# A change to a kernel

A Trainium2 kernel in Tile. Each change is traced through the code before it is run; then its result is given, and at the end why.

## The inputs

From the reference program:

~~~python
kernel_name = 'mk_gnn_preln_d1_gnn_r8_719f78'
~~~

The reference program's inputs, by name, type and shape:

~~~text
x: float32 [12500, 128]
src: int32 [212500]
dst: int32 [212500]
edge_attr_128: float32 [212500, 128]
edge_weight1: float32 [212500, 1]
L0_gnn_Wq: float32 [128, 128]
L0_gnn_bq: float32 [128]
L0_gnn_Wk: float32 [128, 128]
L0_gnn_bk: float32 [128]
L0_gnn_Wv: float32 [128, 128]
L0_gnn_bv: float32 [128]
L0_gnn_Wo: float32 [128, 128]
L0_gnn_bo: float32 [128]
L0_gnn_lam: float32 []
~~~

## The kernel

This version passes the check below. Parts that the changes do not touch are left out, as marked.

~~~python
from contextlib import ExitStack
import concourse.bass as bass
import concourse.tile as tile
from concourse import mybir
from concourse._compat import with_exitstack
F32 = mybir.dt.float32
BF = mybir.dt.bfloat16
I32 = mybir.dt.int32
AF = mybir.ActivationFunctionType
ALU = mybir.AluOpType
AX = mybir.AxisListType
PSUM = bass.MemoryType.PSUM
# ... lines 13 to 20 left out
def general_path(ctx: ExitStack, tc: tile.TileContext, x, src, dst, edge_attr,
                              edge_weight, Wq, bq, Wk, bk, Wv, bv, Wo, bo, lam, out):
    nc = tc.nc
    N, F = x.shape
    E = src.shape[0]
    P = 128
    NH = -(-N // P)
    NREST = N - (NH - 1) * P
    NPART, NFIN = 14, 7
# ... lines 30 to 32 left out
    B = 4
# ... lines 34 to 40 left out
    consts = ctx.enter_context(tc.tile_pool(name="consts", bufs=1))
# ... lines 42 to 45 left out
    jp = consts.tile([P, P], I32, name="jp")
    nc.gpsimd.iota(jp, pattern=[[1, P]], base=0, channel_multiplier=-1)
    ident = consts.tile([P, P], F32, name="ident")
    nc.vector.tensor_scalar(ident, jp, 0.0, None, op0=ALU.is_equal)
# ... lines 50 to 52 left out
    nc.vector.tensor_scalar(ident_hi, ident, float(P), None, op0=ALU.mult)
# ... lines 54 to 58 left out
    nc.gpsimd.iota(slots, pattern=[[1, P]], base=0, channel_multiplier=0,
                   allow_small_or_imprecise_dtypes=True)
# ... lines 61 to 69 left out
    def node_rows(t, lo, hi):
        return t[lo * P:hi * P, :].rearrange("(h p) f -> p h f", p=P)
    nc.vector.memset(x_sb[:, NH - 1, :], 0.0)
    for lo in range(0, NH, NPART):
        hi = min(lo + NPART, NH - 1)
        nc.sync.dma_start(x_sb[:, lo:hi, :], node_rows(x, lo, hi))
# ... lines 76 to 87 left out
    with tc.tile_pool(name="wload", bufs=2) as wload, \
            tc.tile_pool(name="wps", bufs=2, space=PSUM) as wps:
        for w, to in ((Wq, wqv[:, 0, :]), (Wv, wqv[:, 1, :]), (Wk, wk), (Wo, wo)):
# ... lines 91 to 99 left out
    src_i = edges.tile([P, J + 1], I32, name="src_i")
    dst_i = edges.tile([P, J + 1], I32, name="dst_i")
# ... lines 102 to 105 left out
    with tc.tile_pool(name="prep", bufs=1) as prep:
        nc.vector.memset(dst_i[:, J:], 0)
        per_edge(dst, dst_i)
        part = prep.tile([P, J + 1], I32, name="part")
# ... lines 110 to 112 left out
        part = prep.tile([P, J + 1], I32, name="part2")
# ... lines 114 to 116 left out
        weight = prep.tile([P, J + 1], F32, name="weight")
        nc.vector.memset(weight[:, J:], 1.0)
        per_edge(edge_weight.rearrange("e o -> (e o)"), weight)
        lam_sb = prep.tile([P, 1], F32, name="lam_sb")
        nc.sync.dma_start(lam_sb, lam[None, :].to_broadcast([P, 1]))
        nc.gpsimd.tensor_tensor(att, weight, lam_sb.to_broadcast([P, J + 1]), op=ALU.pow)
        blank = prep.tile([P, C * R], F32, name="blank")
# ... lines 124 to 126 left out
    def one_hots(pool, j, nb, p):
        oh_lo = pool.tile([P, B, P], BF, name="oh_lo")
        oh_hi = pool.tile([P, B, NH], BF, name="oh_hi")
        for b in range(nb):
            nc.vector.tensor_scalar(oh_lo[:p, b, :], slots[:p, :], lo_b[:p, j + b:j + b + 1], None,
                                    op0=ALU.is_equal)
            nc.vector.tensor_scalar(oh_hi[:p, b, :], slots[:p, :NH], hi_b[:p, j + b:j + b + 1], None,
                                    op0=ALU.is_equal)
        return oh_lo, oh_hi
    with tc.tile_pool(name="node", bufs=2) as node, \
            tc.tile_pool(name="node_ps", bufs=2, space=PSUM) as node_ps, \
            tc.tile_pool(name="hist", bufs=4) as hist, \
            tc.tile_pool(name="hist_ps", bufs=1, space=PSUM) as hist_ps:
        for lo in range(0, NH, NPART):
            mean = node.tile([P, NPART, 2], F32, name="mean")
            inv = node.tile([P, NPART, 1], F32, name="inv")
            for i in range(NPART):
                stats = node.tile([P, 6], F32, name="stats", bufs=4)
                nc.vector.bn_stats(stats, x_sb[:, lo + i, :])
                nc.vector.bn_aggr(mean[:, i, :], stats)
            nc.scalar.activation(inv, mean[:, :, 1:2], AF.Sqrt, bias=eps)
            nc.vector.reciprocal(inv, inv)
            q_sb = node.tile([P, NPART, F], F32, name="q_sb")
            for i in range(NPART):
                h = node.tile([P, F], F32, name="h", bufs=3)
                nc.vector.tensor_scalar(h, x_sb[:, lo + i, :], mean[:, i, 0:1], inv[:, i, :],
                                        op0=ALU.subtract, op1=ALU.mult)
                h_ps = node_ps.tile([P, P], F32, name="h_ps")
                nc.tensor.transpose(h_ps, h, ident)
                hT = node.tile([P, P], F32, name="hT", bufs=3)
                nc.scalar.activation(hT, h_ps, AF.Relu)
                qv_ps = node_ps.tile([P, 2, F], F32, name="qv_ps")
# ... lines 159 to 176 left out
        before = hist.tile([P, 1], F32, name="before", bufs=1)
        nc.vector.tensor_copy(before, before_ps)
        nc.vector.tensor_scalar(end, upto, before, None, op0=ALU.add)
        nc.vector.tensor_sub(start, end, degree)
    def to_rows(pool, at, shape, name):
        p = shape[0]
        a = pool.tile([P] + shape[1:], I32, name=name + "_a")
        b = pool.tile([P] + shape[1:], I32, name=name + "_b")
        c = pool.tile([P] + shape[1:], I32, name=name + "_c")
        nc.vector.tensor_scalar(a[:p], at, P - 1, 4, op0=ALU.bitwise_and, op1=ALU.logical_shift_left)
        nc.vector.tensor_scalar(b[:p], at, 7, C - 1, op0=ALU.logical_shift_right, op1=ALU.bitwise_and)
        nc.vector.tensor_scalar(c[:p], at, 11, 11, op0=ALU.logical_shift_right,
# ... lines 189 to 192 left out
    with tc.tile_pool(name="work", bufs=3) as work, \
            tc.tile_pool(name="tables", bufs=3) as tables, \
            tc.tile_pool(name="edge_ps", bufs=1, space=PSUM) as edge_ps:
        whole = edge_attr[:J * P, :].rearrange("(p j) f -> p j f", p=P)
        table = start
        for j, nb, p in groups:
# ... lines 199 to 213 left out
            for b in range(nb):
# ... lines 215 to 217 left out
                nc.tensor.matmul(same_ps[:p, b, :p], lo_b[:p, j + b:j + b + 1].to_broadcast([p, p]),
                                 ident_b[:p, :p], start=True, stop=False)
                nc.tensor.matmul(same_ps[:p, b, :p], hi_b[:p, j + b:j + b + 1].to_broadcast([p, p]),
# ... lines 221 to 225 left out
            at = work.tile([P, 2, B], F32, name="at")
            for b in range(nb):
# ... lines 228 to 231 left out
                nc.vector.scalar_tensor_tensor(same[:p, :p], same_ps[:p, b, :p],
                                               dst_f[:p, j + b:j + b + 1], earlier[:p, :p],
                                               op0=ALU.is_equal, op1=ALU.mult,
                                               accum_out=at[:p, 0, b:b + 1])
            for b in range(nb):
                own = work.tile([P, NH], F32, name="own", bufs=2)
                nc.vector.scalar_tensor_tensor(own[:p], slots[:p, :NH], hi_b[:p, j + b:j + b + 1],
                                               first_ps[:p, b, :], op0=ALU.is_equal, op1=ALU.mult,
                                               accum_out=at[:p, 1, b:b + 1])
            place = work.tile([P, B], I32, name="place")
            nc.vector.tensor_add(place[:p, :nb], at[:p, 0, :nb], at[:p, 1, :nb])
# ... lines 243 to 253 left out
            nc.vector.tensor_mul(prod[:p, :nb, 0:2, :], qq[:p, :nb, :, :],
                                 k_ps[:p, :nb, None, :].to_broadcast([p, nb, 2, F]))
# ... lines 256 to 261 left out
            nc.scalar.copy(line[:p, :nb, DST:],
                           dst_f[:p, j:j + nb, None].to_broadcast([p, nb, R - DST]))
# ... lines 264 to 270 left out
    W = 512
    NB = W // P
    lists = ordered.rearrange("(g s e c) r -> s e g (c r)", g=4, s=NS, e=P)
    kept = states.rearrange("(g s e c) r -> s e g c r", g=4, s=NS, e=P)
    with tc.tile_pool(name="scan", bufs=2) as scan, \
            tc.tile_pool(name="scan_ps", bufs=2, space=PSUM) as scan_ps, \
            tc.tile_pool(name="back_ps", bufs=2, space=PSUM) as back_ps:
        last_d, last_m, last_den, last_num = None, None, None, None
        for s in range(NS):
            ls = scan.tile([P, 4, C, R], F32, name="ls", bufs=3)
            nc.sync.dma_start(ls.rearrange("p g c r -> p g (c r)"), lists[s])
            for c0 in range(0, C, NB):
# ... lines 283 to 285 left out
                for to, lo, n in ((logit, 0, R), (weight, ATT, 1), (node_id, DST, 1)):
                    nc.gpsimd.tensor_copy(
                        to.rearrange("p c (g r) -> p g c r", g=4),
                        ls[:, :, c0:c0 + NB, lo:lo + n].to_broadcast([P, 4, NB, R]))
                l_ps = scan_ps.tile([P, W], F32, name="l_ps")
                a_ps = scan_ps.tile([P, W], F32, name="a_ps")
                d_ps = scan_ps.tile([P, W], F32, name="d_ps")
# ... lines 293 to 297 left out
                d = scan.tile([P, W + 1], F32, name="d")
                m = scan.tile([P, W + 1], F32, name="m")
# ... lines 300 to 306 left out
                cut = scan.tile([P, W], F32, name="cut")
                nc.vector.tensor_tensor(cut, d[:, 1:], d[:, :W], op=ALU.not_equal)
                far = scan.tile([P, W], F32, name="far")
                nc.scalar.mul(far, cut, -FAR)
                nc.vector.tensor_tensor_scan(m[:, 1:], far, l_ps, m[:, 0:1], op0=ALU.add, op1=ALU.max)
                fall = scan.tile([P, W], F32, name="fall")
                nc.gpsimd.tensor_tensor(fall, m[:, :W], far, op=ALU.add)
                nc.gpsimd.tensor_tensor(fall, fall, m[:, 1:], op=ALU.subtract)
                keep = scan.tile([P, W], F32, name="keep")
                nc.scalar.activation(keep, fall, AF.Exp, scale=SCALE)
                e = scan.tile([P, W], F32, name="e")
                nc.vector.tensor_sub(e, l_ps, m[:, 1:])
                nc.scalar.activation(e, e, AF.Exp, scale=SCALE)
                ew = scan.tile([P, W], F32, name="ew")
                nc.vector.tensor_mul(ew, e, a_ps)
                den = scan.tile([P, W], F32, name="den")
                num = scan.tile([P, W], F32, name="num")
                nc.vector.tensor_tensor_scan(den, keep, e, 0.0 if last_den is None else last_den,
                                             op0=ALU.mult, op1=ALU.add)
                nc.vector.tensor_tensor_scan(num, keep, ew, 0.0 if last_num is None else last_num,
                                             op0=ALU.mult, op1=ALU.add)
                last_d, last_m = d[:, W:], m[:, W:]
                last_den, last_num = den[:, W - 1:], num[:, W - 1:]
                ts = scan.tile([P, 4, NB, 3, R], F32, name="ts", bufs=3)
                for i, t in enumerate((m[:, 1:], den, num)):
# ... lines 332 to 338 left out
    with tc.tile_pool(name="ends", bufs=1) as ends, \
            tc.tile_pool(name="fin", bufs=2) as fin, \
            tc.tile_pool(name="fin_ps", bufs=2, space=PSUM) as fin_ps:
        valid = ends.tile([P, 4, NH], F32, name="valid")
        pen = ends.tile([P, 4, NH], F32, name="pen")
        spot = ends.tile([P, 4, NH], I32, name="spot")
        some = ends.tile([P, NH], F32, name="some")
        nc.vector.tensor_scalar(some, degree, 0.0, None, op0=ALU.is_gt)
        for g in range(4):
# ... lines 348 to 352 left out
            nc.vector.scalar_tensor_tensor(spot[:, g, :], e_g, -1.0, valid[:, g, :], op0=ALU.add,
                                           op1=ALU.mult)
        nc.vector.tensor_scalar(pen, valid, -1.0, FAR, op0=ALU.add, op1=ALU.mult)
        rows = to_rows(ends, spot, [P, 4, NH], "rows")
        for lo in range(0, NH, NFIN):
# ... lines 358 to 365 left out
            for g in range(4):
                m_g = st[:, :, g, 0:LOG]
                nc.vector.tensor_add(m_g, m_g,
                                     pen[:, g, part, None].to_broadcast([P, NFIN, LOG]))
# ... lines 370 to 374 left out
            for g in range(4):
                w_g = fin.tile([P, NFIN, LOG], F32, name="w_g")
                nc.vector.tensor_sub(w_g, st[:, :, g, 0:LOG], top)
                nc.scalar.activation(w_g, w_g, AF.Exp, scale=SCALE)
# ... lines 379 to 391 left out
            nc.vector.tensor_mul(score, score,
                                 some[:, part, None].to_broadcast([P, NFIN, HEADS]))
            h = fin.tile([P, NFIN, F], F32, name="h")
            nc.vector.tensor_mul(h.rearrange("p n (h d) -> p (n h) d", d=DIM),
                                 v_sb[:, part, :].rearrange("p n (h d) -> p (n h) d", d=DIM),
                                 score.rearrange("p n h -> p (n h)")[:, :, None]
                                 .to_broadcast([P, NFIN * HEADS, DIM]))
            y = fin.tile([P, NFIN, F], F32, name="y")
            for i in range(0, NFIN, B):
# ... lines 401 to 412 left out
                nc.vector.scalar_tensor_tensor(o[:, :nb], o[:, :nb], SLOPE, o[:, :nb], op0=ALU.mult,
                                               op1=ALU.max)
                nc.vector.tensor_add(y[:, i:i + nb], o[:, :nb], x_sb[:, lo + i:lo + i + nb, :])
            hi = min(lo + NFIN, NH - 1)
            nc.sync.dma_start(node_rows(out, lo, hi), y[:, :hi - lo, :])
# ... lines 418 to 420 left out
def ordered_path(ctx: ExitStack, tc: tile.TileContext, flag, x, src, dst, edge_attr, edge_weight,
                 Wq, bq, Wk, bk, Wv, bv, Wo, bo, lam, out):
    nc = tc.nc
    N, F = x.shape
    E = src.shape[0]
    P = 128
    NI = -(-N // P)
    NP = P * NI
    BE, JN = 512, 4
    NB = -(-E // BE)
    S = 5
    T = (NB + S - 1) // S
    G = T - 1
    RB = 4
    RW = NB // RB
    RC = RB * BE
    EL = E - (NB - 1) * BE
    assert S * G + 1 == NB and NB % RB == 0 and EL % JN == 0
    W = 42
    K3 = 3 * W
# ... lines 441 to 443 left out
    NU, CU = NI // 2, 7
    CH = 2 * CU
# ... lines 446 to 454 left out
        of = parts_of(u)
# ... lines 456 to 464 left out
    def pin(inst):
        engine = str(inst.ins.engine)
        if engine in pinned:
            tc.add_manual_dep(inst.ins, pinned[engine], mybir.DependencyInfo(
                mybir.DependencyClass.NoSync, mybir.DependencyReason.DATA), reason="in order")
        pinned[engine] = inst.ins.name
        return inst
    consts = ctx.enter_context(tc.tile_pool(name="consts", bufs=1))
    jp = consts.tile([P, P], I32, name="jp")
    pin(nc.gpsimd.iota(jp, pattern=[[1, P]], base=0, channel_multiplier=-1))
    ident = consts.tile([P, P], F32, name="ident")
    pin(nc.vector.tensor_scalar(ident, jp, 0.0, None, op0=ALU.is_equal))
    eps = consts.tile([P, 1], F32, name="eps")
    pin(nc.vector.memset(eps, EPS))
    root = consts.tile([P, 1], F32, name="root")
    pin(nc.scalar.activation(root, eps, AF.Sqrt))
    third = consts.tile([P, 1], F32, name="third")
    att_t = consts.tile([P, NB, JN], F32, name="att_t")
    threes = att_t.rearrange("p b j -> p (b j)")[:, :W]
    pin(nc.gpsimd.iota(threes, pattern=[[3, W]], base=0, channel_multiplier=-1,
                   allow_small_or_imprecise_dtypes=True))
    nc.vector.tensor_scalar(threes, threes, 0.0, None, op0=ALU.is_le)
    nc.vector.tensor_reduce(third, threes, AX.X, ALU.add)
    before = consts.tile([P, 1], F32, name="before")
    nc.vector.tensor_scalar(before, third, -1.0, None, op0=ALU.mult)
    ones3 = consts.tile([3, P], BF, name="ones3")
    nc.vector.memset(ones3, 1.0)
    wq, wv, wk, wo = [consts.tile([P, F], F32, name=n) for n in ("wq", "wv", "wk", "wo")]
    b3 = consts.tile([3, 3, F], BF, name="b3")
    bv3, bk3, bo3 = [b3[:, i, None, :].to_broadcast([3, JN, F]) for i in range(3)]
    bq_all = consts.tile([P, F], F32, name="bq_all")
    inv = consts.tile([P, NI], F32, name="inv")
    shift = consts.tile([P, NI], F32, name="shift")
    blank = jp.bitcast(F32)[:, :2 * 2 * H3]
    nc.vector.memset(blank, 0.0)
    src_i = consts.tile([P, NB, JN], I32, name="src_i")
    K4 = 1 + S * JN
    shows = consts.tile([K4, JN, S, W], BF, name="shows")
    ends_t = [consts.tile([K4, P], BF, name=f"ends_t{i}") for i in range(2)]
    for to in ends_t:
        nc.vector.memset(to[0:1, :], 1.0)
# ... lines 506 to 512 stand in the diff
    firsts = ends_ab.rearrange("p n i c -> p (n i c)")[:, :FIRST * JN * F].rearrange(
        "p (g j f) -> g p j f", g=FIRST, j=JN)
    end = S * G
    edges = ctx.enter_context(ExitStack())
    gath = edges.enter_context(tc.tile_pool(name="gath", bufs=QQ))
    load = edges.enter_context(tc.tile_pool(name="load", bufs=2))
    def rows_in(to, t, q):
        top, cut = (RW - 1) * RC, 96
        pin(q.dma_start(to[0:cut, :], t[:cut * RC].rearrange("(r c) -> r c", c=RC)))
        pin(q.dma_start(to[cut:RW - 1, :], t[cut * RC:top].rearrange("(r c) -> r c", c=RC)))
        pin(q.dma_start(to[RW - 1:RW, :E - top], t[None, top:E]))
    qqs, st, eas, behind, base_v = {}, {}, {}, {}, {}
    def block_rows(t):
        lo = t if t < G else t - 1
        return lo, slice(0, S * G) if t < G else slice(1, S * G + 1)
    def fetch(t):
        if t >= T:
            return
        at, part = block_rows(t)
        relb = None
        if t < G:
            relb = load.tile([K3, S, BE], BF, name="relb")
            pin(nc.sync.dma_start(relb, rel_d[part].rearrange("(s b) e -> s b e", b=G)
                                  [None, :, at, :].to_broadcast([K3, S, BE])))
        far = load.tile([R, BE + 1], BF, name="far", bufs=4)
        lo = t * BE
        of = bass.AP(far_d.tensor, far_d.offset + lo, [[G * BE, S], [0, H3], [1, BE + 1]])
# ... lines 540 to 544 left out
    def fetch_rows(t, of=range(S)):
# ... lines 546 to 558 left out
    raw = {}
    def gather(g):
        if g < end:
            qq = firsts[g] if g < FIRST else gath.tile([P, JN, F], F32, name="qq")
            s, t = g % S, g // S
            for j in range(JN):
                of, at = (x, raw["i"][t]) if g < RAW else (q_table, src_i)
                rows = pin(nc.gpsimd.indirect_dma_start(
                    out=qq[:, j, :], out_offset=None, in_=of,
                    in_offset=bass.IndirectOffsetOnAxis(
                        ap=at[:, s, j:j + 1] if g < RAW else at[:, s * G + t, j:j + 1], axis=0)))
                if (g - LOOK, j) in behind:
                    tc.add_manual_dep(rows.ins, behind[g - LOOK, j], mybir.DependencyInfo(
                        mybir.DependencyClass.Sync, mybir.DependencyReason.SCHED_ONLY),
                        reason="close behind the products")
            qqs[g] = qq
    few = {}
    def fetch_few():
        few["i"] = consts.tile([EL, 2], I32, name="few_i")
        for i, t in enumerate((src, dst)):
# ... lines 579 to 588 left out
        return t[lo * 2 * P:(lo + n) * 2 * P, :].rearrange("(u p k) c -> p u (k c)", p=P, k=2)
    def nodes_in(to, lo, n, q):
        to = to.rearrange("p (u k) f -> p u (k f)", k=2)
        full = min(lo + n, NU - 1) - lo
        if full < n:
            pin(nc.gpsimd.memset(to[96:, full:, :], 0.0))
            pin(q.dma_start(to[:LAST, full, :],
                            x[(NU - 1) * 2 * P:, :].rearrange("(p k) f -> p (k f)", k=2)))
        pin(q.dma_start(to[:, :full, :], units(x, lo, full, F)))
    with tc.tile_pool(name="prep", bufs=1) as prep, \
            tc.tile_pool(name="node", bufs=2) as node, \
            tc.tile_pool(name="prep_ps", bufs=2, space=PSUM) as prep_ps, \
            tc.tile_pool(name="node_ps", bufs=3, space=PSUM) as node_ps:
        lam_sb = prep.tile([RW, 1], F32, name="lam_sb")
        pin(nc.sync.dma_start(lam_sb, lam[None, :].to_broadcast([RW, 1])))
        w_in = prep.tile([P, 4, F], F32, name="w_in")
        pin(nc.sync.dma_start(w_in[:, 0, :], Wq))
        raw["i"] = []
        for t in range(RT):
            at = prep.tile([P, S, JN], I32, name=f"raw_i{t}")
            pin((nc.sync if t == 0 else nc.scalar).dma_start(
                at, src[:end * BE].rearrange("(s b p j) -> p s b j", s=S, b=G, p=P)[:, :, t, :]))
            raw["i"].append(at)
        tail = E - (RW - 1) * RC
        src_r = prep.tile([RW, RC], I32, name="src_r", tag="step")
# ... lines 614 to 620 stand in the diff
        LOADS = [0, 2, 4] + list(range(CU, NU + 1, CU))
        for lo, hi in zip(LOADS, LOADS[1:]):
            nodes_in(xq[:, 2 * lo:2 * hi, :], lo, hi - lo, nc.sync)
            if lo == 0:
                pin(nc.sync.dma_start(bq_all, bq[None, :].to_broadcast([P, F])))
        rows_in(src_r, src, nc.sync)
        rows_in(weight, edge_weight.rearrange("e o -> (e o)"), nc.sync)
        rows_in(dst_r[:, 1:RC + 1], dst, nc.sync)
        pin(nc.sync.dma_start(dst_r[1:, 0:1], dst[RC - 1:(RW - 1) * RC:RC, None]))
        pin(nc.sync.dma_start(dst_r[:RW - 1, RC + 1:], dst[RC:(RW - 1) * RC + 1:RC, None]))
        b_row = prep.tile([1, 3, F], F32, name="b_row")
        for i, b in enumerate((bv, bk, bo)):
            pin(nc.sync.dma_start(b_row[:, i, :], b[None, :]))
        nc.vector.memset(bases, 0)
        nc.vector.memset(tops, 0)
        nc.vector.memset(heads, N)
        for s in range(S):
            at = s * G * BE
            pin(nc.sync.dma_start(bases[:, :, s:s + 1], dst[None, at:at + G * BE + 1:BE, None]))
            n = min(T, (E - at - HEAD) // BE + 1)
            pin(nc.sync.dma_start(heads[:, :n, s:s + 1],
                                  dst[None, at + HEAD - 1:at + (n - 1) * BE + HEAD:BE, None]))
            n = min(T, (E - at) // BE)
            pin(nc.sync.dma_start(tops[:, :n, s:s + 1],
                                  dst[None, at + BE - 1:at + (n - 1) * BE + BE:BE, None]))
        pin(nc.sync.dma_start(tops[:, T - 1:, S - 1:S], dst[None, E - 1:E, None]))
        for i, w in enumerate((Wv, Wk, Wo)):
            pin(nc.scalar.dma_start(w_in[:, i + 1, :], w))
# ... lines 649 to 666 stand in the diff
                t_ps = prep_ps.tile([P, JN, RW], F32, name="t_ps")
                for j in range(JN):
                    pin(nc.tensor.transpose(t_ps[:, j, :], cols[:, a, j, :], ident[:RW, :RW]))
                pin(nc.vector.tensor_copy(to[:, a:NB:RB, :], t_ps.rearrange("p j r -> p r j")))
        dst_f = dst_r.bitcast(F32)
        src_f = src_r.bitcast(F32)
        rel = dst_f[:, 1:RC + 1]
        got = {}
        def of_tile():
            return prep.tile([P, RC], BF, name="of", tag="of", bufs=2)[:RW]
        def edges_0():
            pin(nc.gpsimd.tensor_copy(src_f, src_r))
            pin(nc.gpsimd.tensor_copy(dst_f, dst_r))
        def edges_1():
            step = got["step"] = prep.tile([RW, RC + 1], F32, name="step", tag="step")
            pin(nc.gpsimd.tensor_sub(step, dst_f[:, 1:], dst_f[:, :RC + 1]))
        def edges_3():
            base_c = prep.tile([RW, RB], F32, name="base_c")
            pin(nc.vector.tensor_copy(base_c, dst_f[:, 1:RC + 1:BE]))
            rel_b = got["rel_b"] = of_tile().rearrange("r (a e) -> r a e", a=RB)
            for a in range(RB):
                pin(nc.vector.tensor_scalar(
                    rel_b[:, a].rearrange("r (j p) -> r j p", j=JN),
                    rel[:, a * BE:(a + 1) * BE].rearrange("r (p j) -> r j p", j=JN),
                    base_c[:, a:a + 1], 1.0, op0=ALU.subtract, op1=ALU.add))
        def cuts():
            of = got["cuts"] = of_tile()
            pin(nc.scalar.activation(of, got["step"][:, :RC], AF.Copy, scale=-FAR))
        def edges_4():
            pin(nc.sync.dma_start(far_d[:NB * BE].rearrange("(r c) -> r c", c=RC), got["cuts"]))
            pin(nc.sync.dma_start(far_d[None, NB * BE:], got["cuts"][0:1, 0:JN]))
            pin(nc.sync.dma_start(rel_d.rearrange("(r a) e -> r a e", a=RB), got["rel_b"]))
        def edges_5():
            bad = got["bad"] = prep.tile([RW, 1], F32, name="bad")
            pin(nc.vector.tensor_reduce(bad, got["step"][:, :RC], AX.X, ALU.min))
        def turn_w(i, to):
            w_ps = prep_ps.tile([P, F], F32, name="t_ps")
            pin(nc.tensor.transpose(w_ps, w_in[:, i, :], ident))
            pin(nc.scalar.copy(to, w_ps))
        def turn_ws():
            for i, to in ((1, wv), (2, wk), (3, wo)):
# ... lines 708 to 714 stand in the diff
            pin(nc.vector.tensor_sub(terms[:, 2], rest, terms[:, 1]))
            for i in range(3):
                pin(nc.sync.dma_start(b3[i:i + 1], terms[:, i]))
        def statistics(rows, *to):
            n = len(rows)
# ... lines 720 to 725 stand in the diff
            pin(nc.vector.tensor_sub(apart, stats[:, :, 1], stats[:, :, 4]))
            pin(nc.vector.tensor_add(sq, stats[:, :, 2], stats[:, :, 5]))
            pin(nc.vector.scalar_tensor_tensor(apart, apart, F / 4.0, apart, op0=ALU.mult,
# ... lines 729 to 736 stand in the diff
        hTs = {}
        def tiles_of(g):
            return range(g * JN, min(NI, (g + 1) * JN))
        def rectify(g):
            for i in tiles_of(g):
                pin(nc.scalar.activation(xq[:, i, :], xq[:, i, :], AF.Relu, bias=shift[:, i:i + 1],
                                         scale=inv[:, i:i + 1]))
        def turn_h(g):
            n = len(tiles_of(g))
            h_ps = node_ps.tile([P, JN, P], F32, name="h_ps")
            for b, i in enumerate(tiles_of(g)):
                pin(nc.tensor.transpose(h_ps[:, b, :], xq[:, i, :], ident))
            hT = hTs[g] = node.tile([P, JN, P], F32, name="hT", bufs=2)
            pin(nc.scalar.copy(hT[:, :n], h_ps[:, :n]))
        def nodes_q(g):
            n = len(tiles_of(g))
            q_ps = node_ps.tile([P, JN, F], F32, name="q_ps")
            for b in range(n):
                pin(nc.tensor.matmul(q_ps[:, b, :], hTs[g][:, b, :], wq, start=(b == 0),
                                     stop=(b == n - 1)))
            q = xq[:, g * JN:g * JN + n, :]
            pin(nc.vector.tensor_add(q, q_ps[:, :n], bq_all[:, None, :].to_broadcast([P, n, F])))
            pin(nc.sync.dma_start(units(q_table, g * 2, n // 2, F),
                                  q.rearrange("p (u k) f -> p u (k f)", k=2)))
            del hTs[g]
        q3s = {}
        def terms_q(g):
            if g < GN:
                n = len(tiles_of(g))
                q = xq[:, g * JN:g * JN + n, :]
                q3 = (node.tile([P, JN, 3, F], BF, name="q3", bufs=1) if g % 4 == 3 else
                      prep.tile([P, JN, 3, F], BF, name="q3w", tag="weight") if g % 4 == 0 else
                      prep.tile([P, JN, 3, F], BF, name="q3o", tag="of", bufs=2))
                q3 = q3s[g] = q3[:, :n]
                pin(nc.scalar.copy(q3[:, :, 0, :], q))
                pin(nc.vector.tensor_sub(q, q, q3[:, :, 0, :]))
            if g > 0:
                n = len(tiles_of(g - 1))
                q = xq[:, (g - 1) * JN:(g - 1) * JN + n, :]
                q3 = q3s.pop(g - 1)
                pin(nc.scalar.copy(q3[:, :, 1, :], q))
                pin(nc.vector.tensor_sub(q3[:, :, 2, :], q, q3[:, :, 1, :]))
                lo = (g - 1) * JN * P
                pin(nc.sync.dma_start(
                    q3_table[3 * lo:3 * (lo + n * P), :].rearrange("(u p k) f -> p u (k f)", p=P, k=6),
# ... lines 782 to 831 stand in the diff
                turn_h(g + 1)
            if g >= 0:
                nodes_q(g)
            ready(g + 4)
            measure(g + 6 + min(max(g, 0), 6))
            if g == -2:
# ... lines 838 to 868 stand in the diff
                edges_5()
        bad = got["bad"]
        found = prep.tile([1, 8], F32, name="found")
        bad_ps = prep_ps.tile([1, P], F32, name="t_ps")
        pin(nc.tensor.transpose(bad_ps[:, :RW], bad, ident[:RW, :RW]))
        nc.vector.tensor_reduce(found[:, 0:1], bad_ps[:, :RW], AX.X, ALU.min)
        nc.vector.tensor_scalar(found[:, 0:1], found[:, 0:1], 0.0, None, op0=ALU.is_lt)
        base_f = prep.tile([1, T, S], F32, name="base_f", tag="terms")
        pin(nc.vector.tensor_copy(base_f, bases))
        top_f = tops.bitcast(F32)
        pin(nc.vector.tensor_copy(top_f, tops))
        head_f = heads.bitcast(F32)
        pin(nc.vector.tensor_copy(head_f, heads))
        nc.vector.tensor_sub(head_f[:, 1:], head_f[:, 1:], top_f[:, :T - 1])
        nc.vector.tensor_reduce(found[:, 6:7], head_f[:, 1:].rearrange("o t s -> o (t s)"), AX.X, ALU.min)
        nc.vector.tensor_scalar(found[:, 6:7], found[:, 6:7], 0.5, None, op0=ALU.is_lt)
        nc.vector.tensor_sub(top_f, top_f, base_f)
        nc.vector.tensor_reduce(found[:, 1:2], top_f.rearrange("o t s -> o (t s)"), AX.X, ALU.max)
        nc.vector.tensor_scalar(found[:, 1:2], found[:, 1:2], float(W) - 0.5, None, op0=ALU.is_gt)
        halo = prep.tile([1, 8], F32, name="halo")
        nc.vector.tensor_tensor(halo[:, 1:S], base_f[:, 0, 1:S], base_f[:, 1, 1:S], op=ALU.is_equal)
        nc.vector.tensor_reduce(found[:, 2:3], halo[:, 1:S], AX.X, ALU.max)
        nc.vector.tensor_sub(halo[:, 0:S - 2], base_f[:, 1, 2:S], base_f[:, 0, 1:S - 1])
        nc.vector.tensor_scalar(halo[:, 0:S - 2], halo[:, 0:S - 2], float(W) - 0.5, None, op0=ALU.is_lt)
        nc.vector.tensor_reduce(found[:, 3:4], halo[:, 0:S - 2], AX.X, ALU.max)
        far = top_f
        nc.vector.tensor_sub(far, base_f, got["due"])
# ... lines 896 to 903 left out
        to = to.rearrange("p k f -> p (k f)")
# ... lines 905 to 918 left out
    class Nodes:
# ... lines 920 to 923 left out
        def load_x(self, to=None):
            self.x = fin.tile([P, JN, F], F32, name="x_in", bufs=5) if to is None else to
            for i, u in enumerate(self.of):
                unit_in(self.x[:, 2 * i:2 * i + 2, :], u)
        def load_sums(self, to=None, more=None):
            self.ab = fin.tile([P, JN, 2, 2 * H3], F32, name="ab", bufs=3) if to is None else to
            for i, u in enumerate(self.of):
                both = slice(2 * i, 2 * i + 2)
# ... lines 932 to 934 left out
                pin(nc.sync.dma_start(self.ab[:, both].rearrange("p k i c -> p k (i c)"), rows(of[0])))
                if len(of) > 1:
                    pin(nc.scalar.dma_start(more[:, both].rearrange("p k i c -> p k (i c)"), rows(of[1])))
        def normalize(self, lo, hi):
            if lo == 0 and self.h is None:
                self.h = fin.tile([P, JN, F], F32, name="h", bufs=4)
            for b in range(lo, min(hi, self.n)):
                n = 2 * self.of[b // 2] + b % 2
                pin(nc.scalar.activation(self.h[:, b, :], self.x[:, b, :], AF.Relu,
                                         bias=shift[:, n:n + 1], scale=inv[:, n:n + 1]))
# ... lines 945 to 962 left out
        def weigh(self, to):
            pin(nc.vector.tensor_mul(
# ... lines 965 to 967 left out
                .to_broadcast([P, self.n * HEADS, DIM])))
        def project_o(self, to):
# ... lines 970 to 973 left out
            pin(nc.scalar.activation(o, to[:, :n], AF.Copy, scale=SLOPE))
# ... lines 975 to 979 left out
        def store(self):
            for i, u in enumerate(self.of):
# ... lines 982 to 988 left out
    for t in range(0, T - 1, 2):
        if len(todo) > 1 and todo[1][0] <= t:
            pairs[t] = Nodes([todo.pop(0)[1], todo.pop(0)[1]])
    rest = [u for _, u in todo] + [u for u in range(NU) if stored_at(u) is None]
    rest = [Nodes(rest[i:i + 2]) for i in range(0, len(rest), 2)]
    with tc.tile_pool(name="work", bufs=2) as work, \
            tc.tile_pool(name="scan", bufs=2) as scan, \
            tc.tile_pool(name="ps", bufs=1, space=PSUM) as ps:
        ks, eTs, qds, q_ps, ohs, lTs = {}, {}, {}, {}, {}, {}
        def one_hots(g):
            if g < end:
# ... lines 1000 to 1002 left out
                pin(nc.scalar.activation(oh, d, AF.Relu, bias=1.0, scale=-1.0))
# ... lines 1004 to 1017 left out
        def spread_q(g):
            s, d = g % S, st[g // S]
            qd_ps = q_ps[g] = ps.tile([P, JN, F], F32, name="qd_ps", bufs=2)
# ... lines 1021 to 1026 left out
        def logits(g):
# ... lines 1028 to 1032 left out
            pin(nc.vector.tensor_mul(prod[:, :, 1, :], qqs[g], q_ps[g]))
            pin(nc.vector.tensor_mul(prod[:, :, 0, :], qqs[g], ks[g]))
# ... lines 1035 to 1037 left out
            del ks[g], qds[g], q_ps[g], qqs[g]
        last = {}
        assert len(rest) <= REST
        for i in range(2):
            ends_t.append(scan.tile([K4, P], BF, name=f"ends_t{i + 2}", bufs=1))
# ... lines 1043 to 1077 left out
        def scan_on(t):
# ... lines 1079 to 1081 left out
            pin(nc.vector.tensor_tensor_scan(u[:, :n], d["far"][:, :n], d["l"] if t < G else l_end,
                                             last.get("u", -FAR), op0=ALU.add, op1=ALU.max))
# ... lines 1084 to 1104 left out
        def powers(t):
# ... lines 1106 to 1108 left out
            if t < G:
                e = back[:, :, :, 0, :]
                pin(nc.vector.tensor_sub(e, lTs[t], mT))
                pin(nc.scalar.activation(e, e, AF.Exp, scale=SCALE))
                del lTs[t]
            else:
                n = HEAD // JN
                pin(nc.scalar.activation(back[:n, :, :, 0, :], mT[:n], AF.Exp, scale=-SCALE))
        def weigh_powers(t):
            at, part = block_rows(t)
            att = att_t[:, part, :].rearrange("p (s b) j -> p j s b", b=G)[:, :, :, at:at + 1]
            back = st[t]["back"]
            n = P if t < G else HEAD // JN
            pin(nc.vector.tensor_mul(back[:n, :, :, 1, :], back[:n, :, :, 0, :],
                                     att[:n].to_broadcast([n, JN, S, H3])))
        def select(t):
            at, part = block_rows(t)
            ends = ends_t[t % 2 if t < G - 1 else t - G + 3]
            pin(nc.sync.dma_start(ends[1:, :], rel_d[part].rearrange("(s b) (j p) -> s b j p", b=G, j=JN)
                                  [:, at, :, :]))
        def show_ends(t):
            sel = st[t]["sel"] = work.tile([P, JN, S, W], F32, name="sel", bufs=3)
            for i in range(0, JN, 2):
                d = small([P, 2, S, W], "d_ps")
                pin(nc.tensor.matmul(d.rearrange("p j s w -> p (j s w)"), ends_t[t % 2 if t < G - 1 else t - G + 3],
                                     shows[:, i:i + 2].rearrange("k j s w -> k (j s w)"),
                                     start=True, stop=True))
                pin(nc.scalar.activation(sel[:, i:i + 2], d, AF.Abs))
            pin(nc.scalar.activation(sel, sel, AF.Relu, bias=1.0, scale=-1.0))
        trios = [(0, (0, 1, 2)), (S - 3, (1, 2))]
        def to_rows(t):
            d = st[t]
            n = P if t < G else HEAD // JN
            w_ps = small([3 * W, 2, 3, 2 * H3], "w_ps")
            for i, (lo, _) in enumerate(trios):
# ... lines 1144 to 1148 left out
            rows = work.tile([3 * W, 2, 3, 2 * H3], F32, name="rows")
            pin(nc.scalar.copy(rows, w_ps))
            d["rows"] = rows
        def put_rows(t, of=range(S)):
            for i, (lo, own) in enumerate(trios):
                for k in own:
# ... lines 1155 to 1158 left out
                    upto = 1 if t == T - 1 and s < S - 1 else W
                    pin(nc.sync.dma_start(
                        sums[s][first:NP][bass.ds(base_v[t][s], upto - first), t % 2, :],
                        st[t]["rows"][k * W + first:k * W + upto, i, k, :]))
# ... lines 1163 to 1167 left out
        def nodes_before(t, s):
            new, old = pairs.get(t - t % 2), pairs.get(t - t % 2 - 2)
            if new and t % 2 == 1 and s == 4:
                new.project_v(small([P, JN, F], "node_ps"))
            if old and t % 2 == 0 and s == 4:
                old.project_o(small([P, JN, F], "node_ps"))
        def nodes_between(t, s):
            new, old = pairs.get(t - t % 2), pairs.get(t - t % 2 - 2)
# ... lines 1176 to 1185 left out
            if new and not even and s == 1:
                new.turn(small([P, JN, P], "node_ps"))
            if new and not even and s == 4:
                new.weigh(new.held)
            if old and even and s == (1 if t < T else 2):
                old.turn(small([P, JN, P], "node_ps"))
# ... lines 1192 to 1196 left out
        assert len(rest) <= len(starts)
# ... lines 1198 to 1200 left out
        def begin_rest(at):
            if at in turned:
                late.update(zip(turned[at], halves(len(turned[at]))))
            for r, (of, begin) in enumerate(zip(rest, starts)):
                if at == begin:
                    to, of.h = halves()
                    of.load_x(to)
                if at == begin + 2:
                    of.normalize(0, 4)
                if at == begin + 3:
                    of.hT = late[r]
                    of.turn(small([P, JN, P], "node_ps"))
            if at == DRAIN - 1:
                for of in rest:
# ... lines 1215 to 1234 left out
        for g in range(end):
            s, t = g % S, g // S
            nodes_before(t, s)
            if g >= FIRST:
                gather(g + LOOK)
# ... lines 1240 to 1281 left out
            begin_rest(g - (end - DRAIN))
            if g < S:
                of = [u for u in range(NU) if g in parts_of(u)]
                pin(nc.scalar.dma_start(
                    sums[g][of[0] * UN:(of[0] + len(of)) * UN].rearrange(
                        "(n p) i c -> p n (i c)", p=P),
                    blank[:, None, :].to_broadcast([P, 2 * len(of), 2 * 2 * H3])))
# ... lines 1289 to 1293 left out
        last_pair.turn(small([P, JN, P], "node_ps"))
        scan_on(G - 1)
        hold(rest[0], "eT_ps")
# ... lines 1297 to 1312 left out
        for r, of in enumerate(rest):
            of.load_sums(ends_ab[:, r * JN:r * JN + of.n], of.more)
        for r, name in ((1, "k_ps"), (2, "qd_ps"), (3, "qd_ps"), (4, "k_ps")):
            hold(rest[r], name)
        last_pair.turn(small([P, JN, P], "node_ps"))
        last_pair.project_o(small([P, JN, F], "node_ps"))
        last_pair.add_x(nc.vector)
        last_pair.store()
        ab = ends_ab[:, :sum(of.n for of in rest)]
        for r, of in enumerate(rest):
# ... lines 1323 to 1325 left out
        score = scan.tile([P, len(rest) * JN, HEADS], F32, name="end_score", bufs=1)
        scores_of(ab, score[:, :ab.shape[1]])
        for r, of in enumerate(rest):
            of.score = score[:, r * JN:(r + 1) * JN]
        for r in range(len(rest) + 2):
            if r < len(rest):
                rest[r].weigh(rest[r].held)
            if 0 <= r - 1 < len(rest):
                rest[r - 1].turn(small([P, JN, P], "node_ps"))
            if 0 <= r - 2:
                rest[r - 2].project_o(small([P, JN, F], "node_ps"))
                rest[r - 2].add_x(nc.vector)
                rest[r - 2].store()
@with_exitstack
def kernel_body(ctx: ExitStack, tc: tile.TileContext, x, src, dst, edge_attr,
                              edge_weight, Wq, bq, Wk, bk, Wv, bv, Wo, bo, lam, out):
    nc = tc.nc
    given = (x, src, dst, edge_attr, edge_weight, Wq, bq, Wk, bk, Wv, bv, Wo, bo, lam, out)
    flags = ctx.enter_context(tc.tile_pool(name="flags", bufs=1))
    flag = flags.tile([1, 1], I32, name="flag")
# ... lines 1346 to 1349 left out
_INS = ['x', 'src', 'dst', 'edge_attr_128', 'edge_weight1', 'L0_gnn_Wq', 'L0_gnn_bq', 'L0_gnn_Wk',
        'L0_gnn_bk', 'L0_gnn_Wv', 'L0_gnn_bv', 'L0_gnn_Wo', 'L0_gnn_bo', 'L0_gnn_lam']
_OUTS = [((12500, 128), 'float32')]
def kernel(**inputs):
# ... lines 1354 to 1360 left out
    for name in _INS:
        a = _np.ascontiguousarray(inputs[name])
        arrays[f"in_{name}_dram"] = a
        args.append(nc.dram_tensor(f"in_{name}_dram", a.shape, _mybir.dt.from_np(a.dtype), kind="ExternalInput").ap())
    for i, (shape, dtype) in enumerate(_OUTS):
        dt = _mybir.dt.from_np(_np.dtype(dtype))
        args.append(nc.dram_tensor(f"out_{i}_dram", shape, dt, kind="ExternalOutput").ap())
# ... lines 1368 to 1370 left out
    got = tuple(r.results[0][f"out_{i}_dram"] for i in range(len(_OUTS)))
    return got[0]
~~~

## The check

Each version is built for the chip and then run in the instruction-level simulator with its race detector on. The run must end, and the outputs must be finite and agree with the reference within bounds. A version can fail by a data race, a semaphore race, a deadlock, NaN or inf, wrong values, a read of memory that it has not written, or a refusal by the build. The simulator fills memory that was never written with NaN and refuses most reads of bytes that still belong to an earlier tile. Tile gives a tile its slot at its first write; tiles of one tag take their slots in the order in which the code first writes them, while other ready work may be reordered; a deadlock over slots is found when the kernel is built.

## Change 1, to the kernel above

~~~diff
--- before.py
+++ after.py
@@ -506,7 +506,7 @@
     bases = consts.tile([1, T, S], I32, name="bases")
     tops = consts.tile([1, T, S], I32, name="tops")
     heads = consts.tile([1, T, S], I32, name="heads")
-    LOOK, QQ, RAW, DRAIN = 18, 20, 12, 12
+    LOOK, QQ, RAW, DRAIN = 18, 20, 10, 12
     FIRST, REST = 3, 5
     AHEAD, RT = LOOK + FIRST, -(-RAW // S)
     ends_ab = consts.tile([P, REST * JN, 2, 2 * H3], F32, name="ends_ab")
@@ -614,7 +614,7 @@
         pin(nc.gpsimd.memset(src_r[96:, tail:], 0))
         weight = prep.tile([RW, RC], F32, name="weight", tag="weight")
         pin(nc.gpsimd.memset(weight[96:, tail:], 1.0))
-        dst_r = prep.tile([RW, RC + 2], I32, name="dst_r")
+        dst_r = prep.tile([RW, RC + 2], I32, name="dst_r", tag="dst")
         pin(nc.gpsimd.memset(dst_r[96:, tail:], N))
         pin(nc.gpsimd.memset(dst_r[:, 0:1], -1))
         xq = prep.tile([P, NI, F], F32, name="xq")
@@ -649,18 +649,21 @@
         lam_v = nc.values_load(lam_sb[0:1, 0:1].bitcast(I32))
         with tc.If(lam_v != 0x3F800000):
             nc.gpsimd.tensor_tensor(weight, weight, lam_sb.to_broadcast([RW, RC]), op=ALU.pow)
-        def show():
-            of = prep.tile([K4, JN, S, W], F32, name="of_f", tag="of", bufs=2)
-            pin(nc.gpsimd.iota(of, pattern=[[1, JN], [JN, S], [0, W]], base=1, channel_multiplier=-1,
-                               allow_small_or_imprecise_dtypes=True))
-            pin(nc.vector.tensor_scalar(shows, of, 0.0, -1.0, op0=ALU.is_equal, op1=ALU.mult))
-            pin(nc.gpsimd.iota(of[0:1], pattern=[[0, JN], [0, S], [1, W]], base=1, channel_multiplier=0,
-                               allow_small_or_imprecise_dtypes=True))
-            pin(nc.vector.tensor_copy(shows[0:1], of[0:1]))
         def when():
             due = got["due"] = prep.tile([1, T, S], F32, name="due", tag="due")
             pin(nc.gpsimd.iota(due, pattern=[[RATE, T], [START, S]], base=0, channel_multiplier=0,
                                allow_small_or_imprecise_dtypes=True))
+        def show_places():
+            both = prep.tile([K4, 2, JN, S, W], F32, name="of_f", tag="dst")
+            of = [both[:, 0], both[0:1, 1]]
+            pin(nc.gpsimd.iota(of[0], pattern=[[1, JN], [JN, S], [0, W]], base=1,
+                               channel_multiplier=-1, allow_small_or_imprecise_dtypes=True))
+            pin(nc.gpsimd.iota(of[1], pattern=[[0, JN], [0, S], [1, W]], base=1,
+                               channel_multiplier=0, allow_small_or_imprecise_dtypes=True))
+            return of
+        def show(of):
+            pin(nc.vector.tensor_scalar(shows, of[0], 0.0, -1.0, op0=ALU.is_equal, op1=ALU.mult))
+            pin(nc.vector.tensor_copy(shows[0:1], of[1]))
         def turn_edges(of, to, which=range(RB)):
             cols = of.rearrange("r (a p j) -> r a j p", a=RB, j=JN)
             for a in which:
@@ -708,7 +711,7 @@
                 turn_w(i, to)
         def biases():
             terms = prep.tile([1, 3, 3, F], BF, name="terms", tag="terms")
-            rest = prep.tile([1, 3, F], F32, name="rest", tag="due")
+            rest = prep.tile([1, 3, F], F32, name="rest", tag="dst")
             pin(nc.vector.tensor_copy(terms[:, 0], b_row))
             pin(nc.vector.tensor_sub(rest, b_row, terms[:, 0]))
             pin(nc.vector.tensor_copy(terms[:, 1], rest))
@@ -720,6 +723,8 @@
             stats = node.tile([P, CH, 6], F32, name="stats", bufs=1)[:, :n]
             for i, row in enumerate(rows):
                 pin(nc.vector.bn_stats(stats[:, i, :], row))
+            return sum_up(stats, n, *to)
+        def sum_up(stats, n, *to):
             sums3 = node.tile([P, 3, CH], F32, name="sums3", bufs=4)[:, :, :n]
             total, apart, sq = sums3[:, 0], sums3[:, 1], sums3[:, 2]
             pin(nc.vector.tensor_add(total, stats[:, :, 1], stats[:, :, 4]))
@@ -729,8 +734,10 @@
                                                op1=ALU.mult))
             pin(nc.vector.tensor_add(sq, sq, apart))
             return *to, total, sq
-        def scale(of, by, total, sq):
+        def root_of(of, by, total, sq):
             pin(nc.scalar.activation(of, sq, AF.Sqrt, bias=eps, scale=1.0 / F))
+            return of, by, total
+        def invert(of, by, total):
             pin(nc.vector.reciprocal(of, of))
             pin(nc.vector.scalar_tensor_tensor(by, total, -0.5, of, op0=ALU.mult, op1=ALU.mult))
         GN = -(-NI // JN)
@@ -782,50 +789,73 @@
                     q3.rearrange("p (u k) t f -> p u (k t f)", k=2)))
         raw["inv"] = [prep.tile([P, S, JN], F32, name=f"raw_inv{t}") for t in range(RT)]
         raw["shift"] = [prep.tile([P, S, JN], F32, name=f"raw_shift{t}") for t in range(RT)]
-        def raw_measure(lo, hi):
-            t = lo // S
-            of, by = [raw[k][t].rearrange("p s j -> p (s j)")[:, (lo - t * S) * JN:(hi - t * S) * JN]
-                      for k in ("inv", "shift")]
-            return statistics([qqs[g][:, j, :] for g in range(lo, hi) for j in range(JN)], of, by)
-        def raw_turn(g):
+        now = {}
+        def raw_measure(lo, hi, g):
+            if g == lo:
+                now["stats"] = node.tile([P, CH, 6], F32, name="stats", bufs=1)
+            for j in range(JN):
+                pin(nc.vector.bn_stats(now["stats"][:, (g - lo) * JN + j, :], qqs[g][:, j, :]))
+            if g == hi - 1:
+                t, n = lo // S, (hi - lo) * JN
+                of, by = [raw[k][t].rearrange("p s j -> p (s j)")
+                          [:, (lo - t * S) * JN:(lo - t * S) * JN + n] for k in ("inv", "shift")]
+                now["sum"] = sum_up(now["stats"][:, :n], n, of, by)
+        def raw_root():
+            now["root"] = root_of(*now.pop("sum"))
+        def raw_invert():
+            invert(*now.pop("root"))
+        def raw_rectify(g):
             s, t = g % S, g // S
             for j in range(JN):
                 row = qqs[g][:, j, :]
                 pin(nc.scalar.activation(row, row, AF.Relu, bias=raw["shift"][t][:, s, j:j + 1],
                                          scale=raw["inv"][t][:, s, j:j + 1]))
+        def raw_turn(g):
             h_ps = node_ps.tile([P, JN, P], F32, name="h_ps")
             for j in range(JN):
                 pin(nc.tensor.transpose(h_ps[:, j, :], qqs[g][:, j, :], ident))
             hT = raw["hT"] = node.tile([P, JN, P], F32, name="hT", bufs=2)
             pin(nc.scalar.copy(hT, h_ps))
-        def raw_q(g):
-            q_ps = node_ps.tile([P, JN, F], F32, name="q_ps")
+        def raw_product(g):
+            q_ps = raw["q"] = node_ps.tile([P, JN, F], F32, name="q_ps")
             for j in range(JN):
                 pin(nc.tensor.matmul(q_ps[:, j, :], raw["hT"][:, j, :], wq, start=(j == 0),
                                      stop=(j == JN - 1)))
-            pin(nc.vector.tensor_add(qqs[g], q_ps, bq_all[:, None, :].to_broadcast([P, JN, F])))
+        def raw_add(g):
+            pin(nc.vector.tensor_add(qqs[g], raw["q"], bq_all[:, None, :].to_broadcast([P, JN, F])))
         def turn_src(a):
             turn_edges(src_f, src_i, [a])
         def turn_att(a):
             turn_edges(weight, att_t, [a])
-        side = {0: [edges_0], 4: [turn_ws], 6: [biases], 9: [(turn_att, 0)], 10: [(turn_att, 1)],
-                11: [(turn_att, 2)], 12: [(turn_att, 3)], 13: [(turn_src, 0)], 14: [(turn_src, 1)],
-                15: [(turn_src, 2)], 16: [(turn_src, 3), edges_1, when], 17: [show], 18: [edges_3]}
-        begun = {-2: range(0, 5), 0: range(5, 10), 17: range(10, RAW)}
+        side = {4: [turn_ws], 5: [edges_0], 10: [(turn_src, 0)], 11: [(turn_src, 1)],
+                12: [(turn_src, 2)], 13: [(turn_src, 3), edges_1],
+                14: [(turn_att, 0)], 15: [(turn_att, 1)], 16: [(turn_att, 2)], 17: [(turn_att, 3)],
+                18: [(raw_measure, 0, 3, 0)], 19: [(raw_measure, 0, 3, 1), edges_3],
+                20: [(raw_measure, 0, 3, 2), raw_root],
+                21: [raw_invert, (raw_measure, 3, 5, 3)], 22: [(raw_measure, 3, 5, 4), raw_root],
+                23: [raw_invert]}
+        begun = {-2: range(0, 7), 5: range(7, 9), 13: range(9, RAW)}
         turn_w(0, wq)
         parts = [(2 * lo, 2 * hi) for lo, hi in zip(LOADS, LOADS[1:])]
+        at = parts.index((CH, 2 * CH))
+        parts[at:at + 1] = [(CH, 20), (20, 2 * CH)]
         measured = []
         def measure(upto):
             while parts and parts[0][0] < (upto + 1) * JN:
                 lo, hi = parts.pop(0)
                 measured.append((lo, statistics([xq[:, i, :] for i in range(lo, hi)],
                                                 inv[:, lo:hi], shift[:, lo:hi])))
+        rooted = []
+        def settle():
+            while rooted:
+                invert(*rooted.pop(0))
         def ready(upto):
             while measured and measured[0][0] < (upto + 1) * JN:
-                scale(*measured.pop(0)[1])
+                rooted.append(root_of(*measured.pop(0)[1]))
         measure(1)
         ready(1)
         for g in range(-2, GN):
+            settle()
             if g + 2 < GN:
                 rectify(g + 2)
             if 0 <= g + 1 < GN:
@@ -838,31 +868,35 @@
                 for of in begun[g]:
                     gather(of)
             for of in side.get(g, []):
-                of[0](of[1]) if isinstance(of, tuple) else of()
+                of[0](*of[1:]) if isinstance(of, tuple) else of()
             if g >= 0:
                 for of in begun.get(g, []):
                     gather(of)
             if g == 9:
                 fetch_edges(0)
                 fetch_few()
+        when()
+        iotas = show_places()
         cuts()
         for g in range(RAW, AHEAD):
             gather(g)
         gather_few()
         edges_4()
-        waiting = []
-        raws = {2 * lo: (lo, min(lo + n, RAW)) for t in range(RT)
-                for lo, n in ((t * S, 3), (t * S + 3, 2)) if lo < RAW}
+        raws = {2: [(raw_measure, 5, 8, 5)], 3: [(raw_measure, 5, 8, 6)],
+                5: [(raw_measure, 5, 8, 7)], 6: [raw_root], 7: [raw_invert],
+                9: [(raw_measure, 8, 10, 8)], 11: [(raw_measure, 8, 10, 9)], 12: [raw_root],
+                13: [raw_invert]}
+        for g in range(RAW):
+            for k, f in enumerate((raw_rectify, raw_turn, raw_product, raw_add)):
+                raws.setdefault(2 * g + k, []).append((f, g))
         for g in range(GN + 1):
             terms_q(g)
-            if g in raws:
-                waiting.append(raw_measure(*raws[g]))
-            if g - 1 in raws:
-                scale(*waiting.pop(0))
-            if g % 2 == 1 and g // 2 < RAW:
-                raw_turn(g // 2)
-            if g % 2 == 0 and 0 < g // 2 <= RAW:
-                raw_q(g // 2 - 1)
+            for of in raws.get(g, []):
+                of[0](*of[1:]) if isinstance(of, tuple) else of()
+            if g == 4:
+                show(iotas)
+            if g == 10:
+                biases()
             if g == 3:
                 fetch(0)
             if g == 2:
~~~

### Trace

1. The hunks, in order.
 - Constants: `RAW` goes 12 → 10. It touches `RT = -(-RAW // S)` (3 → 2), the `raw_i`, `raw_inv` and `raw_shift` tiles, and the source of gathers 10 and 11.
 - `dst_r` gets `tag="dst"` in `prep` (bufs=1).
 - `show` is split into `show_places` (a new `both` tile, tag "dst") and `show(of)`; the "of" tag loses one user.
 - `rest` moves from tag "due" to tag "dst".
 - `statistics` is split and gains `sum_up`; `stats` (bufs=1) and `sums3` (bufs=4) are touched.
 - `scale` becomes `root_of` and `invert`.
 - The raw functions are cut into finer steps, with state in `now` and `raw["q"]`.
 - `side`, `begun`, `parts` and `settle` get a new schedule.
 - The second loop gets a new `raws` table, with `show` at 4 and `biases` at 10.

2. Sizes. N=12500 gives NI=98, NU=49, GN=25, CH=14. K4=21. RC=2048, so `dst_r` takes 2050·4 = 8200 bytes per partition. `both` takes 2·4·5·42·4 = 6720 bytes and `rest` 1536 bytes, so the "dst" slot does not grow. `raw_i2`, `raw_inv2` and `raw_shift2` disappear. Tag "of" is still set by `of_tile` at 4096 bytes. Space does not grow.

3. Is `dst_r` dead when `both` is first written? Its readers are `edges_0` (g=5, in-place conversion), `edges_1` (g=13, `dst_f[:, 1:]`) and `edges_3` (g=19, `base_c` and `rel`). `show_places()` stands after the loop, and `cuts()` and `edges_5` read `step`, not `dst_f`. The gpsimd iota waits on the Vector reads of g=19, which stand earlier in the pinned order. No later line reads `dst_f`. This closes.

4. Is `both` dead when `rest` is first written? `show(iotas)` runs at g == 4 of the second loop and `biases()` at g == 10; both are pinned Vector work in that order. The slot order is dst_r, both, rest, the same as code order. No cycle.

5. Contents of `both`: `of[0] = both[:, 0]` is filled by one iota over [21,4,5,42], and `of[1] = both[0:1, 1]` by another over [1,4,5,42]. `show` reads exactly those two. `both[1:, 1]` stays unwritten and unread. Row 0 of `shows` is first the comparison with zero, then overwritten by `tensor_copy(shows[0:1], of[1])`, as before. `shows` is read first in `show_ends`, in the later work section.

6. Tag "due" now holds only `due`. Tag "terms" is `terms` at second-loop g=10, then `base_f` after that loop; the first write of `base_f` waits on the three DMAs out of `terms` into `b3`. `b3` is used through `bv3`, `bk3` and `bo3`, whose printed definitions are only views; the uses are in omitted lines. Tile tracks those reads, and no consumer is printed between the old and new places.

7. Tag "step": `src_r`, then `step`. `turn_src` runs at g=10, 11, 12, 13, with `(turn_src, 3), edges_1` in that order at 13. `edges_0` at 5 converts `src_f` before g=10. Good. `weight` is read by `turn_att` at 14 to 17 and the first "weight"-tagged `q3` comes at second-loop g=0. Good. "of": `rel_b` (g=19), `cuts`, then `q3o`, with `edges_4` issued before `q3o`.

8. `stats` has bufs=1 and is now held open across iterations. Could `statistics` open another inside? That would deadlock on the pinned Vector order. `parts` = (0,4),(4,8),(8,14),(14,20),(20,28),(28,42),(42,56),(56,70),(70,84),(84,98). `measure(g + 6 + min(max(g,0),6))` takes lo=84 when 4(upto+1)>84, so upto=21. At g=8, upto=20 gives 84<84, false; at g=9, upto=21 is true. All are measured by g=9. The raw groups open at 18–20, 21–22, then second-loop 2–5 and 9–11: disjoint. Row index `(g - lo) * JN + j` peaks at 11 < 14.

9. Are `inv` and `shift` ready for `rectify(g+2)`? Before the loop `measure(1)` and `ready(1)` root lo=0 and 4; `settle()` at g=-2 inverts them, then `rectify(0)`. At g=-2 `ready(2)` finds nothing and `measure(4)` takes 8 and 14. At g=-1 `rectify(1)` uses part (4,8); `ready(3)` roots 8 and 14; `measure(5)` takes 20. At g=0 they are settled before `rectify(2)`, tiles 8–11. At g=1 `rectify(3)` uses 12–15, ready, and `ready(5)` roots 20. `rectify(5)`, tiles 20–23, is at g=3, settled at 2. Part 28 is measured at 1, rooted at 3, settled at 4; `rectify(7)` is at 5. Last: 84 is rooted at g=17, settled at 18, `rectify(21)` at 19. Closed.

10. `sums3`, four slots with longer lives: each first write needs the fourth-previous one inverted. Part 20 (g=-1) needs part 0, inverted at -2. Part 28 (g=1) needs part 4. Part 42 (g=2) needs part 8, inverted at 0. Part 56 (g=4) needs 14. Part 70 (g=6) needs 20, inverted at 2. Part 84 (g=9) needs 28, inverted at 4. Raw sums at 20 and 22 need parts 42 (inverted at 7) and 56 (11); those at second-loop 5 and 11 need 70 (14) and 84 (18). No wait points forwards.

11. The raw gathers: `begun` gives 0–6 at -2, 7–8 at 5, 9 at 13; `range(RAW, AHEAD)` gives 10–20. `firsts` holds 0–2, so `gath` has 18 of its 20 slots. Gathers 10 and 11 now take `q_table` with `src_i[:, s*G+2]`, after all `nodes_q` stores and `turn_src`, like gather 12 before. Measures 0–4 at 18–22 follow their gathers. None needs a later gpsimd item.

12. Raw pipeline: `setdefault(2*g+k)` puts rectify, turn, product and add at 2g to 2g+3. Key 2: measure 5, product(0), rectify(1). Key 3: measure 6, add(0), turn(1). Key 4: product(1), rectify(2). So `raw["hT"]` is read by product(0) before turn(1) replaces it, and `raw["q"]` by add(0) before product(1). The last key is 9·2+3 = 21 < 26. Statistics: 0–2 inverted at loop-one 21; 3–4 at 23; 5–7 inverted at key 7, rectify(5) at key 10; 8–9 at key 13, rectify(8) at key 16. Every measure precedes its in-place rectify. Slices of `raw[k][t]` are [0:12], [12:20] for t=0 and the same for t=1; RT=2 suffices.

13. Dispatch: `of[0](*of[1:])` matches one-argument turns and three-argument measures. `now.pop("sum")` yields of, by, total, sq; `now.pop("root")` yields three, matching `invert`. Each root precedes its pop (20→21, 22→23, 6→7, 12→13). The new operands are SBUF for gpsimd and at most one PSUM input for Vector in `raw_add`.

14. Weighing: the riskiest accesses are the open `stats` tile and the reuse of the "dst" slot. Step 8 closes the first by the last `measure` at g=9, and steps 3 and 4 close the second by `edges_3` at 19 and `show` before `biases`. No fault was found; the forecast is a pass.

Verdict before the run: it passes the check (chance of passing: 88 in 100).

### Result

The version passed the check.

## Why change 1 passed

A near version read memory that it had not written, or went out of bounds:

~~~text
RuntimeError: Attempt to read data for sbuf tensor shift_97 (id: 22) accessed memory that's uninitialized
~~~

From that version to this one:

~~~diff
--- before.py
+++ after.py
@@ -855,6 +855,6 @@
         measure(1)
         ready(1)
-        settle()
         for g in range(-2, GN):
+            settle()
             if g + 2 < GN:
                 rectify(g + 2)
@@ -863,5 +863,4 @@
             if g >= 0:
                 nodes_q(g)
-            settle()
             ready(g + 4)
             measure(g + 6 + min(max(g, 0), 6))
~~~

The riskiest place is the split of `scale`. `root_of` writes square roots into `inv`; `invert` turns them into reciprocals and is the only printed writer of `shift`. In this version `settle()` stands at the top of each trip, before `rectify(g + 2)`. Parts (8,14) and (14,20) are measured at g=-2 and rooted at g=-1. They are inverted at the top of g=0, just before `rectify(2)` reads `shift` for tiles 8 to 11.

The near version calls `settle()` once before the loop, then in each trip after `nodes_q(g)`. Parts 0 and 4 are still ready. At g=-1, however, `settle()` precedes the `ready(3)` that roots 8 and 14, so their `invert` comes only after `rectify(2)` at g=0. The message names `shift_97` as uninitialized. It gives no instruction, but the read is likely the `bias=shift[:, i:i + 1]` of `rectify(2)`. It fits that `shift` is named and not `inv`, which `root_of` had already written. The deciding rule comes from the code and the message: a read traced before the only write of its bytes has nothing to wait for.

The other new lifetimes hold too. `stats` is opened for raw groups only after the last `measure` allocation at g=9, and `both` is written after `edges_3`, the last reader of `dst_r`.

On a chip. No chip run of this version is shown, and a pass in the simulator leaves that open.

The trace in hindsight. The forecast was right. Step 9 decided it: it walks root, settle and rectify through g=-2, -1 and 0, which is exactly where the near version breaks. Recounted, its parts and trips hold, as do the four `sums3` slots of step 10 and the raw keys up to 21 of step 12. Step 14 ranks the open `stats` tile and the "dst" slot as riskiest and leaves out the `settle()` placement that the near run shows to be the tight one; step 9 had closed it. Step 6 leans on left-out lines for the users of `b3`; the pass settles that for the simulator.

To carry over. When a computation is split into stages queued for a later loop trip, walk the first trips and check that the stage making the final write is called before the first reader, and that the drain call's place in the trip keeps it so.
